# A change to a kernel

A Trainium2 kernel in raw Bass. Each change is traced through the code before it is run; then its result is given, and at the end why.

## The inputs

The reference program's inputs, by name, type and shape:

~~~text
L0_attn_x: float32 [8, 512, 256]
L0_attn_w_down_q: float32 [128, 256]
L0_attn_w_down_kv: float32 [128, 256]
L0_attn_w_up_q: float32 [1024, 128]
L0_attn_w_up_k: float32 [1024, 128]
L0_attn_w_up_v: float32 [1024, 128]
L0_attn_w_out: float32 [256, 1024]
L0_attn_ln_scale: float32 [256]
L0_attn_ln_bias: float32 [256]
L0_ffn_w1: float32 [1024, 256]
L0_ffn_b1: float32 [1024]
L0_ffn_w2: float32 [256, 1024]
L0_ffn_b2: float32 [256]
L1_attn_Wq: float32 [256, 256]
L1_attn_Wk: float32 [256, 256]
L1_attn_Wv: float32 [256, 256]
L1_attn_Wo: float32 [256, 256]
L1_ffn_Wg: float32 [256, 8]
L1_ffn_bg: float32 [8]
L1_ffn_W1: float32 [8, 256, 1024]
L1_ffn_b1: float32 [8, 1024]
L1_ffn_W2: float32 [8, 1024, 256]
L1_ffn_b2: float32 [8, 256]
~~~

## The kernel

This version passes the check below. Parts that the changes do not touch are left out, as marked.

~~~python
from contextlib import ExitStack
import numpy as np
import concourse.bass as bass
from concourse import mybir
F32 = mybir.dt.float32
F32R = mybir.dt.float32r
ALU = mybir.AluOpType
ACT = mybir.ActivationFunctionType
AX = mybir.AxisListType
P = 128
B, S, D = 8, 512, 256
T = B * S
NT = S // P
KC = D // P
H0, DH = 16, 64
NP = H0 // 2
FF = 1024
MC = FF // P
H1, DE = 16, 16
NE = 8
TT = T // P
TILE = 256
TB = TILE // P
MAX_TRIPS = T // TILE
CAP = T + TILE
DW = D + 16
WIDE = 2 * KC * FF + MC + D
# ... lines 28 to 30 left out
PE, DVE, ACTE, POOL = range(WORKERS)
class Stage:
# ... lines 33 to 37 left out
    def sb(self, name, shape, dt=F32):
        return self.ctx.enter_context(self.nc.sbuf_tensor(f"{self.name}_{name}", shape, dt))
    def bank(self, name, shape=(P, 512)):
        return self.ctx.enter_context(self.nc.psum_tensor(f"{self.name}_{name}", list(shape), F32))
    def lasting(self, name):
        return self.ctx.enter_context(self.nc.semaphore(f"{self.name}_{name}"))
    def sem(self, name):
        s = self.lasting(name)
        self.cleared.append(s)
        return s
    def meet(self, eng, worker):
        eng.sem_inc(self.arrived, 1)
        eng.wait_ge(self.go[worker], 1)
        eng.sem_clear(self.go[worker])
    def lead(self, eng, workers=WORKERS):
# ... lines 53 to 56 left out
        for go in self.go[:workers]:
            eng.sem_inc(go, 1)
def product(nc, out, l_hi, l_lo, r_hi, r_lo, start, stop, **kw):
    nc.tensor.matmul(out, l_lo, r_hi, start=start, stop=False, **kw)
    nc.tensor.matmul(out, l_hi, r_lo, start=False, stop=False, **kw)
    return nc.tensor.matmul(out, l_hi, r_hi, start=False, stop=stop, **kw)
def layer_norm(nc, dve, x, out, stats, mean_var, var_eps, std, rstd, shift, ready, done, root_done):
    sem, n = done
# ... lines 65 to 71 left out
    nc.vector.tensor_scalar(var_eps, mean_var[:, :, 1], EPS, None, ALU.add).then_inc(sem, 1)
# ... lines 73 to 78 left out
    for t in range(tiles):
        nc.vector.tensor_scalar(out[:, t, :], x[:, t, :], rstd[:, t:t + 1], shift[:, t:t + 1],
                                ALU.mult, ALU.add).then_inc(sem, 1)
# ... lines 82 to 88 left out
def stage_f(nc, x, w1_rows, w1_t, w2_t, b1, b2, wd_t, ln_sb, ident_d, part, latents):
    with ExitStack() as ctx:
        st = Stage(nc, ctx, "f")
        sb, bank, sem = st.sb, st.bank, st.sem
        ident = sb("ident", [P, P])
        ones = sb("ones", [P, P])
        b1_c = sb("b1_c", [P, MC])
        b2_row = sb("b2_row", [P, D])
        alpha1 = sb("alpha1", [P, MC])
        alpha2 = sb("alpha2", [P, 2, D])
        sign1 = sb("sign1", [P, KC, FF], F32R)
        sign2 = sb("sign2", [P, MC, D], F32R)
        w1r = sb("w1r", [P, MC, D])
        w1s = sb("w1s", [P, KC, FF])
        w2s = sb("w2s", [P, MC, D])
        w2abs = sb("w2abs", [P, MC, D])
# ... lines 105 to 114 left out
        g = sb("g", [P, MC, S])
        g_hi = sb("g_hi", [P, MC, S], F32R)
        g_lo = sb("g_lo", [P, MC, S], F32R)
# ... lines 118 to 127 left out
        pU = [bank(f"pU{i}") for i in range(3)]
        pY = [bank(f"pY{i}", (P, 2, D)) for i in range(2)]
# ... lines 130 to 156 left out
        y_done = sem("y_done")
# ... lines 158 to 160 left out
        with nc.Block() as block:
            @block.sync
            def _(sp):
                def one(sp, b, more):
                    sp.wait_ge(stored, 16)
                    sp.sem_clear(stored)
                    sp.sem_inc(out_free, 1)
# ... lines 168 to 181 left out
                sp.dma_start(b1_c[:], b1).then_inc(loaded, 16)
                sp.dma_start(b2_row[:], b2).then_inc(loaded, 16)
# ... lines 184 to 186 left out
                sp.sem_inc(stored, 16)
# ... lines 188 to 194 left out
            def _(pool):
# ... lines 196 to 199 left out
                nc.gpsimd.tensor_tensor(wd_lo[:], wd[:], wd_hi[:], ALU.subtract).then_inc(wd_split, 1)
                st.meet(pool, POOL)
                with pool.Fori(0, B) as b:
                    nc.gpsimd.tensor_tensor(base[:], x_t[:], xn[:], ALU.add).then_inc(base_done, 1)
                    for c in range(KC):
# ... lines 205 to 207 left out
                        nc.gpsimd.tensor_tensor(hT_lo[:, c, :], hT[:, c, :], hT_hi[:, c, :],
                                                ALU.subtract).then_inc(hT_split, 1)
                    pool.wait_ge(base_done, 1)
                    for t in range(NT):
                        nc.gpsimd.tensor_tensor(base[:, t, :], base[:, t, :], b2_row[:],
                                                ALU.add).then_inc(base_done, 1)
# ... lines 214 to 217 left out
            def _(act):
# ... lines 219 to 226 left out
                def one(more):
                    for m in range(MC):
                        act.wait_ge(up_done, m + 1)
                        for dst in (g, g_hi):
                            nc.scalar.activation(dst[:, m, :], pU[m % 3][:], ACT.Gelu, bias=b1_c[:, m:m + 1],
# ... lines 232 to 239 left out
                    act.wait_ge(gelu_done, 2 * MC)
# ... lines 241 to 255 left out
            def _(dve):
# ... lines 257 to 263 left out
                def x_low():
                    for c in range(KC):
                        dve.wait_ge(xT_hi_done, c + 1)
                        nc.vector.tensor_tensor(xT_lo[:, c, :], pX[c][:], xT_hi[:, c, :],
                                                ALU.subtract).then_inc(xT_lo_done, 1)
                    dve.wait_ge(xT_lo_done, KC)
                    dve.wait_ge(ln_step, 2 * LN_ALL)
                def one(more):
                    for c in range(KC):
                        dve.wait_ge(h_done, c + 1)
                        nc.vector.tensor_scalar(hT[:, c, :], pX[c][:], ln[:, 0, c:c + 1], ln[:, 1, c:c + 1],
                                                ALU.mult, ALU.add).then_inc(hT_f_done, 1)
                    for m in range(MC):
                        dve.wait_ge(gelu_done, 2 * m + 2)
                        nc.vector.tensor_tensor(g_lo[:, m, :], g[:, m, :], g_hi[:, m, :],
                                                ALU.subtract).then_inc(g_lo_done, 1)
                    for i in range(2):
                        dve.wait_ge(c_hi_done, i + 1)
                        nc.vector.tensor_tensor(c_parts[:, 2 + i, :], pX[i][:], c_parts[:, i, :],
                                                ALU.subtract).then_inc(c_lo_done, 1)
# ... lines 284 to 286 left out
                    for i in range(2):
                        dve.wait_ge(down_done, i + 1)
                        nc.vector.tensor_tensor(y[:, 2 * i:2 * i + 2, :], pY[i][:], alpha2[:],
                                                ALU.mult).then_inc(y_done, 1)
                    dve.wait_ge(base_done, 1 + NT)
                    dve.wait_ge(out_free, 1)
                    for i in range(2):
                        dve.wait_ge(y_done, i + 1)
                        nc.vector.tensor_tensor(out[:, 2 * i:2 * i + 2, :], y[:, 2 * i:2 * i + 2, :],
                                                base[:, 2 * i:2 * i + 2, :], ALU.add).then_inc(out_done, 1)
# ... lines 297 to 302 left out
                nc.vector.tensor_reduce(alpha1[:], w1r[:], AX.X, ALU.add,
# ... lines 304 to 307 left out
                for i in range(2):
                    nc.vector.tensor_scalar(alpha2[:, i, :], pY[0][:, 0, :], 1.0 / FF, None,
# ... lines 310 to 316 left out
            def _(pe):
                def transposes(src, done):
                    for c in range(KC):
                        for t in range(NT):
                            last = nc.tensor.transpose(pX[c][:, t * P:(t + 1) * P],
                                                       src[:, t, c * P:(c + 1) * P], ident[:])
                        last.then_inc(done, 1)
                def one(more):
                    transposes(h, h_done)
                    for m in range(MC):
                        if m >= 3:
                            pe.wait_ge(gelu_done, 2 * (m - 2))
                        for c in range(KC):
                            w = sign1[:, c, m * P:(m + 1) * P]
                            nc.tensor.matmul(pU[m % 3][:], w, xT_lo[:, c, :], start=(c == 0), stop=False)
                            last = nc.tensor.matmul(pU[m % 3][:], w, xT_hi[:, c, :], start=False,
# ... lines 333 to 335 left out
                    for i in range(2):
                        for c in range(KC):
                            cols = slice((2 * c + i) * P, (2 * c + i + 1) * P)
                            last = product(nc, pX[i][:], wd_hi[:, cols], wd_lo[:, cols],
                                           hT_hi[:, c, :], hT_lo[:, c, :], c == 0, c == KC - 1)
                        last.then_inc(c_done, 1)
                    for t in range(NT):
# ... lines 343 to 346 left out
                        for m in range(MC):
                            if t == 0:
                                pe.wait_ge(g_lo_done, m + 1)
                            for part_ in (g_lo, g_hi):
                                last = nc.tensor.matmul(pY[t // 2][:, t % 2, :], part_[:, m, t * P:(t + 1) * P],
                                                        sign2[:, m, :], start=(m == 0 and part_ is g_lo),
                                                        stop=(m == MC - 1 and part_ is g_hi))
# ... lines 354 to 363 left out
                for m in range(MC):
                    last = nc.tensor.matmul(pY[0][:, 0, :], ones[:], w2abs[:, m, :],
                                            start=(m == 0), stop=(m == MC - 1))
# ... lines 367 to 376 left out
def stage_a(nc, wq_t, wk_t, wv_t, wo_t, rope_c, rope_s, neg_blocks_d, ident_d, part, latents, inverses, x1):
    with ExitStack() as ctx:
        st = Stage(nc, ctx, "a")
        sb, sem = st.sb, st.lasting
# ... lines 381 to 393 left out
        w_split = sem("w_split")
# ... lines 395 to 418 left out
        with ExitStack() as ctx2:
            raw = {n: ctx2.enter_context(nc.sbuf_tensor(f"a_raw_{n}", [P, f], F32)) for n, (_, f) in names.items()}
            with nc.Block() as block:
                @block.sync
                def _(sp):
                    for n, (src, _) in names.items():
                        sp.dma_start(raw[n][:], src).then_inc(loaded, 16)
                    for dst, src in ((ident, ident_d), (neg_blocks, neg_blocks_d), (cos, rope_c), (sin, rope_s), (wo, wo_t)):
                        sp.dma_start(dst[:], src).then_inc(loaded, 16)
                @block.scalar
                def _(act):
                    act.wait_ge(loaded, 16 * (len(names) + 5))
                    for n in names:
                        nc.scalar.copy(w_hi[n][:], raw[n][:]).then_inc(w_split, 1)
                @block.vector
                def _(dve):
                    for i, n in enumerate(names):
                        dve.wait_ge(w_split, i + 1)
                        nc.vector.tensor_tensor(w_lo[n][:], raw[n][:], w_hi[n][:],
                                                ALU.subtract).then_inc(w_lo_done, 1)
# ... lines 439 to 453 left out
        RQ = 2
# ... lines 455 to 509 left out
        with nc.Block() as block:
            @block.sync
            def _(sp):
# ... lines 513 to 523 left out
                def swap(u):
# ... lines 525 to 527 left out
                    for i in range(4):
                        to, frm = slice(32 * i, 32 * i + 32), slice(32 * (i ^ 1), 32 * (i ^ 1) + 32)
# ... lines 530 to 561 left out
            def _(pe):
# ... lines 563 to 567 left out
                def queries_and_keys(u):
# ... lines 569 to 571 left out
                    cols = slice(P * p, P * p + P)
                    for j, w in enumerate("qk"):
                        last = product(nc, pair[:, j, :], w_hi[w][:, cols], w_lo[w][:, cols],
                                       c[:, j, :], c[:, 2 + j, :], True, True)
                    last.then_inc(done, 1)
                def values(b, half, i):
                    pair, done = begin("values", b, half, i)
                    pe.wait_ge(latents_in, 16 * (b + 1))
                    cols = slice(half * 512, half * 512 + 512)
                    for j in range(2):
                        ts = slice((2 * i + j) * P, (2 * i + j + 1) * P)
                        last = product(nc, pair[:, j, :], c[:, 1, ts], c[:, 3, ts], w_hi["v"][:, cols],
                                       w_lo["v"][:, cols], True, True)
                    last.then_inc(done, 1)
                def scores(u, t):
                    pair, done = begin("max", u, t)
                    pe.wait_ge(qk_hi_done, u + 1)
                    for h in range(2):
                        rows = slice(64 * h, 64 * h + 64)
# ... lines 591 to 598 left out
                def shifted(u, t):
# ... lines 600 to 604 left out
                    ks = slice(t * P, (t + 1) * P)
                    hi, lo = qk_hi[:, u % RQ, :, :], qk_lo[:, u % RQ, :, :]
                    for i, (k, q) in enumerate(((lo, hi), (hi, lo), (hi, hi))):
                        for h in range(2):
                            rows = slice(64 * h, 64 * h + 64)
# ... lines 610 to 612 left out
                    for h in range(2):
                        rows = slice(64 * h, 64 * h + 64)
# ... lines 615 to 637 left out
                def project_out(b, t):
                    pair, done = begin("out", b, t)
                    pe.wait_ge(norm_done, NP // 2 * (b + 1))
                    ts = slice(t * P, (t + 1) * P)
                    for p in range(NP):
                        last = nc.tensor.matmul(pair[:, 0, 0:D], att[:, (NP * b + p) % RA, ts], wo[:, p * D:(p + 1) * D],
# ... lines 644 to 678 left out
            def _(dve):
# ... lines 680 to 697 left out
                def invert(g, half):
                    cols = slice(half * S // 2, (half + 1) * S // 2)
# ... lines 700 to 703 left out
                def normalise(k):
                    dve.wait_ge(inv_in, 32 * (2 * k // GROUP + 1))
                    dve.wait_ge(att_out, 2 * k + 2)
                    two = slice(2 * k % RA, 2 * k % RA + 2)
# ... lines 708 to 710 left out
                def add_out(b, t):
                    pair, read = wait_filled(dve, "out", b, t)
                    dve.wait_ge(part_in, 16 * (b + 1))
                    nc.vector.tensor_tensor(x_t[:, t, :], pair[:, 0, 0:D], x_t[:, t, :], ALU.add).then_inc(read, 1)
# ... lines 715 to 743 left out
            def _(act):
# ... lines 745 to 749 left out
                def values(b, half, i):
# ... lines 751 to 758 left out
                    act.sem_inc(read, 1)
# ... lines 760 to 784 left out
            def _(pool):
                def rope(u):
                    pool.wait_ge(swapped_in, 64 * (u + 1))
                    wait_read(pool, "qk", u)
                    nc.gpsimd.tensor_tensor(by_cos[:, u % 2, :, :], by_cos[:, u % 2, :, :], swapped[:],
                                            ALU.add).then_inc(rope_done, 1)
                def qk_low(u):
# ... lines 792 to 794 left out
                    nc.gpsimd.tensor_tensor(qk_lo[:, u % RQ, :, :], by_cos[:, u % 2, :, :], qk_hi[:, u % RQ, :, :],
                                            ALU.subtract).then_inc(qk_lo_done, 1)
                def add_up(u, t):
# ... lines 798 to 804 left out
                    nc.gpsimd.tensor_tensor(total[:, u % 2, :, :], before, pr[:, n % RP, :, :],
                                            ALU.add).then_inc(summed, 1)
# ... lines 807 to 822 left out
def stage_b(nc, wq_t, wk_t, wvg_t, wo_t, bg, own2_d, causal_d, blocks_d, before_d, ident_d,
            lower_d, ids_d, starts_d, thresholds_d, weights, x1, out, dens, invs, rows, dispatch):
    with ExitStack() as ctx:
        st = Stage(nc, ctx, "b")
        sb, sem = st.sb, st.lasting
# ... lines 828 to 831 left out
        before = sb("before", [P, NE, NE])
# ... lines 833 to 837 left out
        raw = {n: sb(f"raw_{n}", [P, f]) for n, (_, f) in names.items()}
# ... lines 839 to 875 left out
        pad = sb("pad", [P, TB, DW])
# ... lines 877 to 880 left out
        trips = dispatch.trips
# ... lines 882 to 886 left out
        w_split = sem("w_split")
# ... lines 888 to 951 left out
        with nc.Block() as block:
            @block.sync
            def _(sp):
# ... lines 955 to 975 left out
                for n, (src, _) in names.items():
                    sp.dma_start(raw[n][:], src).then_inc(loaded, 16)
                for dst, src in ((ident, ident_d), (own2, own2_d), (causal, causal_d), (blocks, blocks_d),
                                 (before, before_d), (bg_row, bg), (wo, wo_t), (lower, lower_d), (ids, ids_d),
                                 (starts, starts_d), (thresholds, thresholds_d)):
                    sp.dma_start(dst[:], src).then_inc(loaded, 16)
                load(1)
                sp.dma_start(dispatch.raw[:], weights[0:P, :]).then_inc(padded, 16)
                for b in range(B + 1):
# ... lines 985 to 989 left out
                    if b == B - 1:
                        sp.wait_ge(counted, 4)
                        sp.dma_start(out[T:T + TILE, :].rearrange("(t p) d -> p t d", p=P), pad[:, :, 0:D]).then_inc(padded, 16)
                        for e in range(NE):
                            count = sp.value_load(counts[0:1, e:e + 1], min_val=0, max_val=T)
                            sp.dma_start(rows[bass.ds(count + e * CAP, TILE), :].rearrange("(t p) d -> p t d", p=P),
# ... lines 996 to 1000 left out
            def _(pe):
# ... lines 1002 to 1012 left out
                def project(w, b, out_c):
                    bank, done = begin(w, b, out_c)
                    wait_read(pe, "x", b, NC1 - 1)
                    for c in range(KC):
                        cols = slice(c * D + out_c * P, c * D + (out_c + 1) * P)
                        last = product(nc, bank[:], w_hi[w][:, cols], w_lo[w][:, cols], xT_hi[:, c, :], xT_lo[:, c, :],
                                       c == 0, c == KC - 1)
                    last.then_inc(done, 1)
                def values(b, t):
                    bank, done = begin("v", b, t)
                    ts = slice(t * P, (t + 1) * P)
                    for c in range(KC):
                        cols = slice(c * VG, (c + 1) * VG)
                        last = product(nc, bank[:, 0:VG], xT_hi[:, c, ts], xT_lo[:, c, ts], w_hi["v"][:, cols],
# ... lines 1027 to 1034 left out
                def scores(b, t):
                    n = NT * b + t
                    ts = slice(t * P, (t + 1) * P)
                    for c in range(NC1):
# ... lines 1039 to 1043 left out
                        for i in range(4):
                            rows = slice(32 * i, 32 * i + 32)
                            last = nc.tensor.matmul(pA[:, i, 2 * P * c:2 * P * (c + 1)].rearrange("p (o q) -> p o q", o=2),
                                                    kT[rows, b % 2, c, ts], q_own[rows, b % 2, c, :, ts],
# ... lines 1048 to 1134 left out
            def _(dve):
# ... lines 1136 to 1142 left out
                def x_low(b, c):
                    bank, read = wait_filled(dve, "x", b, c)
                    dve.wait_ge(xT_hi_done, NC1 * b + c + 1)
                    nc.vector.tensor_tensor(xT_lo[:, c, :], bank[:], xT_hi[:, c, :], ALU.subtract).then_inc(read, 1)
                def feature(w, b, c):
# ... lines 1148 to 1151 left out
                    nc.vector.scalar_tensor_tensor(out=(qT if w == "q" else kT)[:, b % 2, c, :], in0=bank[:], scalar=0.0,
                                                   in1=ex[:, c, :], op0=ALU.max, op1=ALU.add).then_inc(read, 1)
# ... lines 1154 to 1179 left out
                def normalise(b, t):
                    dve.wait_ge(inv_in, 64 * (b + 1))
                    ts = slice(t * P, (t + 1) * P)
                    nc.vector.tensor_tensor(o[:, b % 2, :, ts], o[:, b % 2, :, ts], inv_rows[:, :, ts],
                                            ALU.mult).then_inc(norm_done, 1)
                def add_out(b, t):
                    bank, read = wait_filled(dve, "out", b, t)
                    nc.vector.tensor_tensor(x_t[:, b % RX, t, :], bank[:, 0:D], x_t[:, b % RX, t, :],
                                            ALU.add).then_inc(read, 1)
                def over(m, shape):
                    return m[:].unsqueeze(2).to_broadcast(shape)
                def choose(b):
# ... lines 1192 to 1198 left out
                    step(1, nc.vector.tensor_tensor(lg[:], lg[:], bg_row[:].unsqueeze(1).to_broadcast(by_e), ALU.add))
                    step(2, nc.vector.tensor_reduce(top[:], lg[:], AX.X, ALU.max))
                    step(3, nc.vector.tensor_tensor(lg[:], lg[:], over(top, by_e), ALU.subtract))
                    dve.wait_ge(gate_exp, b + 1)
                    step(4, nc.vector.tensor_reduce(tot[:], gate[:], AX.X, ALU.add))
                    step(5, nc.vector.reciprocal(tot[:], tot[:]))
                    step(6, nc.vector.tensor_tensor(gate[:], gate[:], over(tot, by_e), ALU.mult))
                    for t in range(NT):
                        mine = gate[:, t, :].unsqueeze(2).to_broadcast([P, NE, NE])
                        others = gate[:, t, :].unsqueeze(1).to_broadcast([P, NE, NE])
                        es = slice(NE * t, NE * t + NE)
# ... lines 1210 to 1212 left out
                    for t in range(NT):
                        es = slice(NE * t, NE * t + NE)
                        last = nc.vector.tensor_tensor(same[:, es, :], same[:, es, :], before[:], ALU.mult)
                    step(8, last)
                    step(9, nc.vector.tensor_tensor(more[:], more[:], same[:], ALU.add))
                    step(10, nc.vector.tensor_reduce(rank[:].rearrange("p t e -> p (t e)"), more[:], AX.X, ALU.add))
                    step(11, nc.vector.tensor_scalar(first[:], rank[:], 0.5, None, ALU.is_lt))
                    step(12, nc.vector.tensor_scalar(sel[:], rank[:], 1.5, None, ALU.is_lt))
                def count_tiles():
# ... lines 1222 to 1226 left out
                    nc.vector.tensor_reduce(n_trips[:], above[:], AX.X, ALU.add).then_inc(counted, 1)
                    dve.wait_ge(counted, 3)
                    nc.vector.tensor_scalar(trips[:], n_trips[:], 1.0, None, ALU.add).then_inc(counted, 1)
# ... lines 1230 to 1238 left out
                for i, n in enumerate(names):
                    dve.wait_ge(w_split, i + 1)
                    nc.vector.tensor_tensor(w_lo[n][:], raw[n][:], w_hi[n][:], ALU.subtract).then_inc(w_lo_done, 1)
# ... lines 1242 to 1266 left out
            def _(act):
# ... lines 1268 to 1275 left out
                def exponential(w, b, c):
# ... lines 1277 to 1282 left out
                    nc.scalar.activation(ex[:, c, :], bank[:], ACT.Relu, scale=-1.0).then_inc(neg_done, 1)
# ... lines 1284 to 1326 left out
                for n in names:
                    nc.scalar.copy(w_hi[n][:], raw[n][:]).then_inc(w_split, 1)
# ... lines 1329 to 1331 left out
                norm_root(1)
                for b in range(B):
                    for t in range(NT):
                        if b + 1 < B:
                            make(b + 1, t)
                        if t == 1:
                            take_ranks(b)
                        take_out(b, t)
                    if b + 2 < B:
                        norm_root(b + 2)
            @block.gpsimd
            def _(pool):
                for dst, value in ((v, 1.0), (inv_rows, 0.0), (ones, 1.0), (pad, 0.0)):
                    nc.gpsimd.memset(dst[:], value).then_inc(fills, 1)
                nc.gpsimd.memset(xm[:, :, :, D:DW], 0.0).then_inc(fills, 1)
                pool.wait_ge(fills, 5)
                pool.wait_ge(loaded, 16 * (len(names) + 11))
                def own_queries(b):
                    for c in range(NC1):
                        wait_read(pool, "q", b, c)
                        if b >= 2:
                            pool.wait_ge(a_done, NT * (b - 1))
                        for i in range(2):
                            nc.gpsimd.tensor_scalar(q_own[:, b % 2, c, i, :], qT[:, b % 2, c, :], own2[:, i:i + 1], None,
                                                    ALU.mult).then_inc(q_own_done, 1)
                def add_state(b, t):
                    pool.wait_ge(state_out, (NT - 1) * b + t + 1)
                    if b >= 1:
                        pool.wait_ge(o_done, NT * (b - 1) + t + 2)
                    if t == 2:
                        pool.wait_ge(state_sum, (NT - 2) * b + 1)
                    nc.gpsimd.tensor_tensor(state[:, t, :, :, :], state[:, t - 1, :, :, :], part[:],
                                            ALU.add).then_inc(state_sum, 1)
                def add_chosen(b):
                    pool.wait_ge(gate_step, GATE * (b + 1))
                    if b >= 1:
                        wait_read(pool, "rank", b - 1)
                        nc.gpsimd.tensor_copy(prior[:, 0, :], prior[:, NT, :]).then_inc(prior_step, 1)
                    else:
                        nc.gpsimd.memset(prior[:, 0, :], 0.0).then_inc(prior_step, 1)
                    for t in range(NT):
                        pool.wait_ge(prior_step, (NT + 1) * b + t + 1)
                        nc.gpsimd.tensor_tensor(prior[:, t + 1, :], prior[:, t, :], sel[:, t, :], ALU.add).then_inc(prior_step, 1)
                def find_slots(b):
                    wait_read(pool, "rank", b)
                    if b >= 1:
                        pool.wait_ge(sent[(b - 1) % 2], 32 * NT * ((b - 1) // 2 + 1))
                    if b >= 2:
                        pool.wait_ge(sent[b % 2], 32 * NT * (b // 2))
                    def step(n, ins):
                        ins.then_inc(slot_step, 1)
                        pool.wait_ge(slot_step, SLOT * b + n)
                    step(1, nc.gpsimd.tensor_tensor(ranks[:, 0:NT, :], ranks[:, 0:NT, :], starts[:], ALU.add))
                    for i, chosen in enumerate((first, sel)):
                        step(2 + i, nc.gpsimd.tensor_tensor(place[:, i, :, :], ranks[:, 0:NT, :], chosen[:], ALU.mult))
                    for n, w in enumerate((4, 2, 1)):
                        step(4 + n, nc.gpsimd.tensor_tensor(place[:, :, :, 0:w], place[:, :, :, 0:w], place[:, :, :, w:2 * w], ALU.add))
                    step(7, nc.gpsimd.tensor_tensor(place[:, 1, :, 0], place[:, 1, :, 0], place[:, 0, :, 0], ALU.subtract))
                    step(8, nc.gpsimd.tensor_copy(slots[:], place[:, :, :, 0]))
                    nc.gpsimd.tensor_copy(xm[:, b % 2, :, D:D + 1], ids[:, NT * b:NT * b + NT].unsqueeze(2)).then_inc(slot_step, 1)
                    pool.wait_ge(slot_step, SLOT * b + SLOT)
                def send(b):
                    for t in range(NT):
                        for i in range(2):
                            pool.indirect_dma_start(out=rows, out_offset=bass.IndirectOffsetOnAxis(ap=slots[:, i, t:t + 1], axis=0),
                                                    in_=xm[:, b % 2, t, :], in_offset=None).then_inc(sent[b % 2], 16)
                nc.gpsimd.tensor_scalar(pad[:, :, D:D + 1], ids[:, 0:TB].unsqueeze(2), float(T), None, ALU.add).then_inc(fills, 1)
                pool.wait_ge(fills, 6)
                own_queries(0)
                for b in range(B):
                    add_chosen(b)
                    add_state(b, 1)
                    if b + 1 < B:
                        own_queries(b + 1)
                    find_slots(b)
                    add_state(b, 2)
                    send(b)
                for i in range(2):
                    pool.wait_ge(sent[i], 32 * NT * (B // 2))
def stage_c(nc, weights, ident_d, rows, out, dispatch):
# ... lines 1412 to 1424 stand in the diff
        raw1 = [r[:, slice(*parts[0])].rearrange("p (c f) -> p c f", f=FF) for r in raw]
        raw2 = [r[:, slice(*parts[1])].rearrange("p (m d) -> p m d", d=D) for r in raw]
        raw_b1 = [r[:, slice(*parts[2])] for r in raw]
        raw_b2 = [r[:, slice(*parts[3])] for r in raw]
        RH, LAG = 4, 3
        x_t = sb("x_t", [P, TB, DW])
# ... lines 1431 to 1438 stand in the diff
        pX = [st.bank(f"pX{c}", (P, TILE)) for c in range(KC)]
        pU = [st.bank(f"pU{i}", (P, TILE)) for i in range(RH)]
        pY = [st.bank(f"pY{t}", (P, D)) for t in range(TB)]
# ... lines 1442 to 1450 stand in the diff
        xT_hi_done = sem("xT_hi_done")
# ... lines 1452 to 1458 stand in the diff
        y_sent = sem("y_sent")
        ids_in = sem("ids_in")
        ids_done = sem("ids_done")
        def tiles_of(eng, e):
            return eng.value_load(trips[0:1, e:e + 1], min_val=1, max_val=MAX_TRIPS)
        def row_of(e, i):
            return nc.s_assert_le(i, MAX_TRIPS - 1) * TILE + e * CAP
        def seen(eng, s, n):
            eng.wait_ge(s, n)
            eng.sem_clear(s)
        with nc.Block() as block:
            @block.sync
            def _(sp):
                def load(at):
# ... lines 1473 to 1481 stand in the diff
                    if e + 1 < NE:
                        load_weights(e + 1)
                    with sp.Fori(0, tiles_of(sp, e)) as i:
                        load(row_of(e, i))
                load(0)
            @block.tensor
            def _(pe):
                def transposes():
                    seen(pe, x_in, 16)
                    for c in range(KC):
                        for t in range(TB):
                            last = nc.tensor.transpose(pX[c][:, t * P:(t + 1) * P], x_t[:, t, c * P:(c + 1) * P], ident[:])
                        last.then_inc(xT_done, 1)
                def up(w, m):
                    for c in range(KC):
                        cols = slice(m * P, (m + 1) * P)
                        last = product(nc, pU[m % RH][:], w1_hi[w][:, c, cols], w1_lo[w][:, c, cols], xT_hi[:, c, :],
# ... lines 1499 to 1509 stand in the diff
                transposes()
                for e in range(NE):
                    w = e % 2
# ... lines 1513 to 1529 stand in the diff
                    for c in range(KC):
                        act.wait_ge(xT_done, c + 1)
                        nc.scalar.copy(xT_hi[:, c, :], pX[c][:]).then_inc(xT_hi_done, 1)
                    act.sem_clear(xT_done)
# ... lines 1534 to 1549 stand in the diff
                def x_low():
                    for c in range(KC):
                        dve.wait_ge(xT_hi_done, c + 1)
                        if c == KC - 1:
                            dve.sem_clear(xT_hi_done)
                        nc.vector.tensor_tensor(xT_lo[:, c, :], pX[c][:], xT_hi[:, c, :],
                                                ALU.subtract).then_inc(xT_lo_done, 1)
# ... lines 1557 to 1572 stand in the diff
                            dve.wait_ge(down_done, t + 1)
                            if t == TB - 1:
                                dve.sem_clear(down_done)
                            nc.vector.tensor_tensor(y[:, t, :], pY[t][:], b2_row[w][:], ALU.add).then_inc(y_done, 1)
            @block.gpsimd
# ... lines 1578 to 1590 stand in the diff
                                   allow_slow_non_contiguous=True).then_inc(ids_in, 16)
                    pool.wait_ge(ids_in, 16)
                    pool.wait_ge(y_done, 1)
                    nc.gpsimd.tensor_copy(ids[:], ids_f[:]).then_inc(ids_done, 1)
                    seen(pool, ids_done, 1)
                    for t in range(TB):
                        if t == TB - 1:
                            seen(pool, y_done, TB)
                        pool.indirect_dma_start(out=out, out_offset=bass.IndirectOffsetOnAxis(ap=ids[:, t:t + 1], axis=0),
                                                in_=y[:, t, :], in_offset=None, compute_op=ALU.add).then_inc(y_sent, 16)
                    pool.wait_ge(y_sent, 16 * TB)
                    for s in (ids_in, y_sent):
                        pool.dma_reset(range(s.num, s.num + 1))
                        pool.sem_clear(s)
                    pool.sem_inc(y_free, 1)
                for e in range(NE):
                    if e + 1 < NE:
# ... lines 1608 to 1613 stand in the diff
    c, s = np.cos(freqs), np.sin(freqs)
    return (np.ascontiguousarray(np.concatenate([c, c, c, c])).astype(np.float32),
            np.ascontiguousarray(np.concatenate([s, -s, s, -s])).astype(np.float32))
def neg_blocks():
    m = np.zeros((P, NT, P), np.float32)
    for h in range(2):
        for t in range(NT):
            m[DH * h + t, t, :] = -1.0
    return m
def by_group(m):
    w = np.zeros((4, CL, 4, m.shape[1]), np.float32)
    for g in range(4):
        for j in range(4):
            h = 8 * (g // 2) + 2 * j + g % 2
            w[j, :DE, g, :] = m[DE * h:DE * h + DE]
    return w.reshape(P, 4, m.shape[1])
def lay_out(a):
    even, odd = np.arange(0, DH, 2), np.arange(1, DH, 2)
    rows = (DH * np.arange(H0)[:, None] + np.concatenate([even, odd])[None]).ravel()
    by_chunk = lambda m: m.reshape(-1, P, m.shape[-1]).transpose(1, 0, 2).reshape(P, -1)
    down = np.stack([a["L0_attn_w_down_q"], a["L0_attn_w_down_kv"]])
    cos, sin = rope_tables()
    return {
        "x": a["L0_attn_x"].reshape(T, D),
        "w1_rows": a["L0_ffn_w1"],
        "w1_t": a["L0_ffn_w1"].T,
        "w2_t": a["L0_ffn_w2"].T,
        "b1": a["L0_ffn_b1"].reshape(MC, P).T,
        "b2": np.broadcast_to(a["L0_ffn_b2"], (P, D)),
        "ident_d": np.eye(P, dtype=np.float32),
        "wd_t": down.reshape(2, P, KC, P).transpose(3, 2, 0, 1).reshape(P, -1),
        "wq_t": a["L0_attn_w_up_q"][rows].T,
        "wk_t": a["L0_attn_w_up_k"][rows].T,
        "wv_t": a["L0_attn_w_up_v"].T,
        "wo_t": by_chunk(a["L0_attn_w_out"].T),
        "ln_sb": np.stack([a["L0_attn_ln_scale"].reshape(KC, P), a["L0_attn_ln_bias"].reshape(KC, P)]).transpose(2, 0, 1),
        "rope_c": cos,
        "rope_s": sin,
        "neg_blocks": neg_blocks(),
        "l1_wq": by_chunk(a["L1_attn_Wq"].T),
        "l1_wk": by_chunk(a["L1_attn_Wk"].T),
        "l1_wvg": by_chunk(np.concatenate([a["L1_attn_Wv"].T, a["L1_ffn_Wg"]], 1)),
        "l1_wo": by_group(a["L1_attn_Wo"].T),
        "bg": np.broadcast_to(a["L1_ffn_bg"], (P, NE)),
        "own2_d": np.repeat(np.tile(np.eye(2, dtype=np.float32), (4, 1)), DE, axis=0),
        "causal_d": np.triu(np.ones((P, P), np.float32)),
        "blocks_d": np.repeat(np.repeat(np.eye(8, dtype=np.float32), DE, axis=0)[:, :, None], CL, axis=2),
        "weights": np.concatenate([
            a["L1_ffn_W1"].reshape(NE, KC, P, FF).transpose(0, 2, 1, 3).reshape(NE, P, -1),
            a["L1_ffn_W2"].reshape(NE, MC, P, D).transpose(0, 2, 1, 3).reshape(NE, P, -1),
            a["L1_ffn_b1"].reshape(NE, MC, P).transpose(0, 2, 1),
            np.broadcast_to(a["L1_ffn_b2"][:, None, :], (NE, P, D))], 2).reshape(NE * P, WIDE),
        "ids": np.arange(T, dtype=np.float32).reshape(TT, P).T,
        "starts": np.broadcast_to(CAP * np.arange(NE, dtype=np.float32), (P, NT, NE)),
        "thresholds": np.broadcast_to(TILE * np.arange(1, MAX_TRIPS, dtype=np.float32), (P, NE, MAX_TRIPS - 1)),
        "lower_d": np.triu(np.ones((P, P), np.float32), 1),
        "before_d": np.broadcast_to(np.tril(np.ones((NE, NE)), -1).astype(np.float32), (P, NE, NE)),
    }
class Dispatch:
    def __init__(self, nc, ctx):
        self.trips = ctx.enter_context(nc.sbuf_tensor("d_trips", [P, NE], mybir.dt.int32))
        self.raw = ctx.enter_context(nc.sbuf_tensor("d_raw", [P, WIDE], F32))
SCRATCH = {"part": (T, D), "x1": (T + S, D), "latents": ((B + 1) * P, 4 * S), "inverses": (2, 2, GROUP, S),
           "dens": (2, 4, 4 * S), "invs": (2, 4, 4 * S), "rows": (NE * CAP, DW)}
def program(nc, aps):
    def of(names):
        return [aps[n] for n in names.split()]
    stage_f(nc, *of("x w1_rows w1_t w2_t b1 b2 wd_t ln_sb ident_d part latents"))
    stage_a(nc, *of("wq_t wk_t wv_t wo_t rope_c rope_s neg_blocks ident_d part latents inverses x1"))
    with ExitStack() as ctx:
        dispatch = Dispatch(nc, ctx)
        stage_b(nc, *of("l1_wq l1_wk l1_wvg l1_wo bg own2_d causal_d blocks_d before_d ident_d lower_d ids starts "
                        "thresholds weights x1 out dens invs rows"), dispatch)
        stage_c(nc, *of("weights ident_d rows out"), dispatch)
def kernel(**inputs):
    import concourse.bacc as bacc
    from concourse.bass_utils import run_bass_kernel_spmd
    arrays = {n: np.ascontiguousarray(v) for n, v in lay_out({k: np.asarray(v) for k, v in inputs.items()}).items()}
    nc = bacc.Bacc("TRN2", target_bir_lowering=False, num_devices=1)
    aps = {n: nc.dram_tensor(f"in_{n}", a.shape, F32, kind="ExternalInput").ap() for n, a in arrays.items()}
    for n, shape in SCRATCH.items():
        aps[n] = nc.dram_tensor(f"mid_{n}", shape, F32, kind="Internal").ap()
    aps["out"] = nc.dram_tensor("out_x", (T + TILE, D), F32, kind="ExternalOutput").ap()
# ... lines 1697 to 1699 left out
~~~

## The check

Each version is built for the chip and then run in the instruction-level simulator with its race detector on. The run must end, and the outputs must be finite and agree with the reference within bounds. A version can fail by a data race, a semaphore race, a deadlock, NaN or inf, wrong values, a read of memory that it has not written, or a refusal by the build. The simulator fills memory that was never written with NaN and refuses most reads of bytes that still belong to an earlier tile.

## Change 1, to the kernel above

~~~diff
--- before.py
+++ after.py
@@ -1412,13 +1412,11 @@
     with ExitStack() as ctx:
         st = Stage(nc, ctx, "c")
         sb, sem = st.sb, st.lasting
-        trips = dispatch.trips
-        raw = [dispatch.raw, sb("raw", [P, WIDE])]
+        trips, RW = dispatch.trips, 3
+        raw = [dispatch.raw] + [sb(f"raw{i}", [P, WIDE]) for i in range(1, RW)]
         ident = sb("ident", [P, P])
         w1_hi = [sb(f"w1_hi{i}", [P, KC, FF], F32R) for i in range(2)]
         w1_lo = [sb(f"w1_lo{i}", [P, KC, FF], F32R) for i in range(2)]
-        w2_hi = [sb(f"w2_hi{i}", [P, MC, D], F32R) for i in range(2)]
-        w2_lo = [sb(f"w2_lo{i}", [P, MC, D], F32R) for i in range(2)]
         b1_c = [sb(f"b1_c{i}", [P, MC]) for i in range(2)]
         b2_row = [sb(f"b2_row{i}", [P, D]) for i in range(2)]
         parts = ((0, KC * FF), (KC * FF, 2 * KC * FF), (2 * KC * FF, 2 * KC * FF + MC), (2 * KC * FF + MC, WIDE))
@@ -1431,8 +1429,6 @@
         xT_hi = sb("xT_hi", [P, KC, TILE], F32R)
         xT_lo = sb("xT_lo", [P, KC, TILE], F32R)
         h = sb("h", [P, RH, TILE])
-        h_hi = sb("h_hi", [P, RH, TILE], F32R)
-        h_lo = sb("h_lo", [P, RH, TILE], F32R)
         y = sb("y", [P, TB, D])
         ids_f = sb("ids_f", [P, TB])
         ids = sb("ids", [P, TB], mybir.dt.int32)
@@ -1442,9 +1438,10 @@
         ident_in = sem("ident_in")
         first_hi = sem("first_hi")
         first_lo = sem("first_lo")
-        raw_in = [sem(f"raw_in{i}") for i in range(2)]
+        raw_in = [sem(f"raw_in{i}") for i in range(RW)]
         w_split = sem("w_split")
         splits = sem("splits")
+        experts_done = sem("experts_done")
         x_in = sem("x_in")
         x_free = sem("x_free")
         xT_done = sem("xT_done")
@@ -1452,7 +1449,6 @@
         xT_lo_done = sem("xT_lo_done")
         up_done = [sem(f"up_done{i}") for i in range(RH)]
         relu_done = [sem(f"relu_done{i}") for i in range(RH)]
-        h_lo_done = [sem(f"h_lo_done{i}") for i in range(RH)]
         down_done = sem("down_done")
         y_done = sem("y_done")
         y_free = sem("y_free")
@@ -1473,9 +1469,9 @@
                     seen(sp, x_free, 1)
                     sp.dma_start(x_t[:], rows[bass.ds(at, TILE), :].rearrange("(t p) d -> p t d", p=P)).then_inc(x_in, 16)
                 def load_weights(e):
-                    if e >= 2:
-                        sp.wait_ge(splits, e - 1)
-                    sp.dma_start(raw[e % 2][:], weights[e * P:(e + 1) * P, :]).then_inc(raw_in[e % 2], 16)
+                    if e >= RW:
+                        sp.wait_ge(experts_done, e - RW + 1)
+                    sp.dma_start(raw[e % RW][:], weights[e * P:(e + 1) * P, :]).then_inc(raw_in[e % RW], 16)
                 sp.dma_start(ident[:], ident_d).then_inc(ident_in, 16)
                 sp.sem_inc(x_free, 1)
                 for e in range(NE):
@@ -1499,11 +1495,10 @@
                                        xT_lo[:, c, :], c == 0, c == KC - 1)
                     last.then_inc(up_done[m % RH], 1)
                 def down(w, m):
-                    seen(pe, h_lo_done[m % RH], 1)
+                    seen(pe, relu_done[m % RH], 1)
                     for t in range(TB):
-                        ts = slice(t * P, (t + 1) * P)
-                        last = product(nc, pY[t][:], h_hi[:, m % RH, ts], h_lo[:, m % RH, ts], w2_hi[w][:, m, :],
-                                       w2_lo[w][:, m, :], m == 0, m == MC - 1)
+                        last = nc.tensor.matmul(pY[t][:], h[:, m % RH, t * P:(t + 1) * P], raw2[w][:, m, :],
+                                                start=(m == 0), stop=(m == MC - 1))
                         if m == MC - 1:
                             last.then_inc(down_done, 1)
                 pe.wait_ge(ident_in, 16)
@@ -1513,17 +1508,17 @@
                     if e:
                         pe.wait_ge(splits, e)
                     else:
-                        pe.wait_ge(first_lo, 2)
+                        pe.wait_ge(first_lo, 1)
                     with pe.Fori(0, tiles_of(pe, e)):
                         seen(pe, xT_lo_done, KC)
                         for m in range(MC):
                             up(w, m)
                             if m >= LAG:
-                                down(w, m - LAG)
+                                down(e % RW, m - LAG)
                             if m == MC - 3:
                                 transposes()
                         for m in range(MC - LAG, MC):
-                            down(w, m)
+                            down(e % RW, m)
             @block.scalar
             def _(act):
                 def x_high():
@@ -1534,16 +1529,16 @@
                     act.sem_inc(x_free, 1)
                 nc.scalar.copy(w1_hi[0][:], raw1[0]).then_inc(first_hi, 1)
                 x_high()
-                for dst, src in ((w2_hi[0], raw2[0]), (b1_c[0], raw_b1[0]), (b2_row[0], raw_b2[0])):
+                for dst, src in ((b1_c[0], raw_b1[0]), (b2_row[0], raw_b2[0])):
                     nc.scalar.copy(dst[:], src).then_inc(first_hi, 1)
+                act.wait_ge(first_hi, 3)
                 for e in range(NE):
                     w = e % 2
                     with act.Fori(0, tiles_of(act, e)):
                         for m in range(MC):
                             seen(act, up_done[m % RH], 1)
-                            for dst in (h, h_hi):
-                                nc.scalar.activation(dst[:, m % RH, :], pU[m % RH][:], ACT.Relu,
-                                                     bias=b1_c[w][:, m:m + 1]).then_inc(relu_done[m % RH], 1)
+                            nc.scalar.activation(h[:, m % RH, :], pU[m % RH][:], ACT.Relu,
+                                                 bias=b1_c[w][:, m:m + 1]).then_inc(relu_done[m % RH], 1)
                         x_high()
             @block.vector
             def _(dve):
@@ -1557,16 +1552,11 @@
                 dve.wait_ge(first_hi, 1)
                 nc.vector.tensor_tensor(w1_lo[0][:], raw1[0], w1_hi[0][:], ALU.subtract).then_inc(first_lo, 1)
                 x_low()
-                dve.wait_ge(first_hi, 4)
-                nc.vector.tensor_tensor(w2_lo[0][:], raw2[0], w2_hi[0][:], ALU.subtract).then_inc(first_lo, 1)
+                dve.wait_ge(first_hi, 3)
                 dve.sem_inc(y_free, 1)
                 for e in range(NE):
                     w = e % 2
                     with dve.Fori(0, tiles_of(dve, e)):
-                        for m in range(MC):
-                            seen(dve, relu_done[m % RH], 2)
-                            nc.vector.tensor_tensor(h_lo[:, m % RH, :], h[:, m % RH, :], h_hi[:, m % RH, :],
-                                                    ALU.subtract).then_inc(h_lo_done[m % RH], 1)
                         x_low()
                         seen(dve, y_free, 1)
                         for t in range(TB):
@@ -1578,13 +1568,13 @@
             def _(pool):
                 def split(e):
                     w = e % 2
-                    pool.wait_ge(raw_in[w], 16 * ((e + 1) // 2))
-                    for dst, src in ((b1_c, raw_b1), (b2_row, raw_b2), (w1_hi, raw1), (w2_hi, raw2)):
-                        nc.gpsimd.tensor_copy(dst[w][:], src[w]).then_inc(w_split, 1)
-                    pool.wait_ge(w_split, 4)
-                    for dst, src, hi in ((w1_lo, raw1, w1_hi), (w2_lo, raw2, w2_hi)):
-                        nc.gpsimd.tensor_tensor(dst[w][:], src[w], hi[w][:], ALU.subtract).then_inc(w_split, 1)
-                    seen(pool, w_split, 6)
+                    r = e % RW
+                    pool.wait_ge(raw_in[r], 16 * (e // RW + (r > 0)))
+                    for dst, src in ((b1_c, raw_b1), (b2_row, raw_b2), (w1_hi, raw1)):
+                        nc.gpsimd.tensor_copy(dst[w][:], src[r]).then_inc(w_split, 1)
+                    pool.wait_ge(w_split, 3)
+                    nc.gpsimd.tensor_tensor(w1_lo[w][:], raw1[r], w1_hi[w][:], ALU.subtract).then_inc(w_split, 1)
+                    seen(pool, w_split, 4)
                     pool.sem_inc(splits, 1)
                 def send(at):
                     pool.dma_start(ids_f[:], rows[bass.ds(at, TILE), D:D + 1].rearrange("(t p) o -> p (t o)", p=P),
@@ -1608,6 +1598,7 @@
                         split(e + 1)
                     with pool.Fori(0, tiles_of(pool, e)) as i:
                         send(row_of(e, i))
+                    pool.sem_inc(experts_done, 1)
 def rope_tables():
     inv_freq = 1.0 / 10000.0 ** (np.arange(0, DH, 2, dtype=np.float32) / DH)
     freqs = np.outer(np.arange(S, dtype=np.float32), inv_freq)[:, (2 * np.arange(32)) % 32].T
~~~

### Trace

1. The diff, hunk by hunk.
   - Buffers: `raw` grows from two slots to `RW` = 3. `w2_hi` and `w2_lo` (two each), `h_hi` and `h_lo` go.
   - Semaphores: `raw_in` grows to three, `experts_done` is new, and `h_lo_done` goes.
   - SP: `load_weights(e)` waits `experts_done >= e - RW + 1` for e >= 3 and fills `raw[e % RW]`.
   - PE: `down` waits `relu_done[m % RH]` and runs one fp32 matmul of `h` by `raw2[e % RW]` into `pY[t]`. The wait for expert 0 is `first_lo` 1.
   - ACT: `first_hi` now totals 3 with an added wait, and there is one Relu per m instead of two.
   - DVE: the `w2_lo` split and the whole `h_lo` loop go.
   - Pool: `split` uses `r = e % RW`, four `w_split` steps, and `sem_inc(experts_done, 1)` after each expert.

2. Space. `WIDE` = 4096 + 8 + 256 = 4360 floats, so one more raw slot costs 17440 bytes. Four w2 buffers of 8192 bytes and two h buffers of 4096 bytes leave, 40960 bytes in all. The total shrinks.

3. Is the new matmul legal? `h` is declared F32 and `raw2` is a view of an F32 tile, both in SBUF. The stationary slice is 128 columns, and the output is [128, 256] fp32, 1 KiB in one bank. `start=(m == 0)` and `stop=(m == MC - 1)` frame one group per `pY[t]`. Stage f multiplies F32 `ones` by F32 `w2abs` in the same way.

4. Are the `raw_in` counts right? The wait is 16 * (e // 3 + (r > 0)). For e=1 it is 16 on slot 1, for e=2 16 on slot 2, and for e=3 16 on slot 0, whose expert 0 data came from stage b. For e=4 it is 32 on slot 1; for e=6, 32 on slot 0; for e=7, 48 on slot 1. Each equals the number of loads issued to that slot times 16.

5. Can a load overwrite a raw slot in use? Load 3 into slot 0 waits `experts_done >= 1`. Pool raises it after its sends for expert 0, each past `seen(pool, y_done, TB)`. `y_done` follows `down_done`, placed on the last `down` matmul for each t, and the Trainium skill states that matmuls complete in program order. The PE reads of slot 0 are therefore finished. The ACT and DVE reads of slot 0 precede them through `first_hi` and `first_lo`.

6. Could the later load wait hang? At iteration e, SP waits for experts 0 to e-2. The last tile of e-2 needs only the transposes of the first tile of e-1, and SP issued all loads of e-1 in its previous iteration. `split(e-1)` needs weights that were requested at iteration e-2. No cycle appears.

7. Startup counts. ACT raises `first_hi` for `w1_hi`, `b1_c` and `b2_row`, three in all, so the ACT and DVE waits for 3 are met. DVE raises `first_lo` once, after `first_hi` 1, and PE waits for 1. In `split`, three copies then one subtract give 4, matching `seen(pool, w_split, 4)`.

8. Is `h` overwritten early? ACT writes slot 0 for m=4 after `up_done[0]` from `up(4)`. PE issues `down(0)` at m=3, before `up(4)`, so its read is complete. For the next tile, m=0 follows `down(5)` to `down(7)`, and slot 0 was last read by `down(4)` at m=7. This holds.

9. Is `pU` overwritten early? `up(4)` follows the wait of `down(0)` on `relu_done[0]`, raised by the only Relu that reads that bank. At a tile boundary, `down(4)` to `down(7)` have waited for all four banks. `relu_done` is cleared by PE before the later `up` that allows the next increment.

10. Removed block, first wait. DVE's `seen(dve, relu_done[m % RH], 2)` also kept `x_low` behind all ups of the tile. Does `xT_lo` now race? `x_low` waits `xT_hi_done`; ACT raises it in `x_high`, after its loop has seen all eight `up_done` values. The PE reads of `xT_lo` by `up(7)` are complete by then, so ACT's order replaces the removed wait.

11. Removed block, second effect: `pY`. DVE's body for tile i is now `x_low()` for tile i+1, `seen(dve, y_free, 1)`, then the adds from `pY[t]`. What holds PE's `down` at m=0 of tile i+1 behind those adds? In the old code `down` waited `h_lo_done`, raised by DVE in its next trip, after the adds of tile i on DVE's strict FIFO. Now it waits `relu_done[0]`, raised by ACT.

12. The path of PE through tile 1, by hand. PE ends tile 0 with `down(7)`, raising `down_done` to 1 and 2. It then meets `seen(pe, xT_lo_done, KC)`, which DVE satisfied in `x_low`, before the `pY` adds. `up(0)` to `up(3)` need only `xT` and free `pU` banks. ACT answers `up_done[0]` with a Relu and raises `relu_done[0]`. PE then runs `down(0)` with `start=True` into `pY[0]`, then `pY[1]`. No link in this chain comes after DVE's reads of tile 0.

13. Does another wait close it? At an expert change PE waits `splits >= e`, and `split(e)` stands before pool's sends of expert e-1, so it proves nothing about that expert's last tile. `transposes()` waits `x_in`, fed through `x_free` from ACT. `y_free` holds DVE, not PE; if pool's send is slow, DVE can still be waiting there while PE overwrites. PE's loop is wholly printed and has no other wait. Each expert has at least one trip (`min_val=1`), so the second tile always occurs. The access is unordered on every run.

14. Does `down_done` suffer too? PE may raise it for tile 1 at m=7 while DVE has not yet cleared tile 0's count, with no order between them. That comes four or more m steps after the first unordered write to `pY`.

15. Weighing. The raw ring, the counts, `h`, `pU` and `xT_lo` hold. The certain fault is that PE's first `down` of the second tile writes `pY` unordered with DVE's reads for the first. The Trainium skill also warns that TensorE and VectorE on one bank and quadrant collide. The unordered `down_done` clear ranks second, and wrong values would only follow from these. The forecast is a data race on `pY`.

Verdict before the run: it fails with a data race (chance of passing: 4 in 100).

### Result

The version failed with a data race.

~~~text
PsumBankConflict: PSUM bank conflict (core 0): PE WRITE(c_pY0) and the earlier DVE READ(c_pY0) both use PSUM bank 6, partitions 0-31, and nothing orders them: the earlier instruction is DVE instruction #1428 and engine PE is only synchronized with DVE instructions through #1427.
Prior Instruction I-17320 : DVE TensorTensor wait:S[c_down_done]>=1 out=[dt.float32@c_y_set:[[512, 128], [1, 256]]] in=[dt.float32@c_pY0_set:[[256, 128], [1, 256]], dt.float32@c_b2_row0_set:[[256, 128], [1, 256]]] op=AluOpType.add  update:S[c_y_done]++1
Current Instruction I-16110 :  PE Matmult out=[dt.float32@c_pY0_set:[[256, 128], [1, 256]]] in=[dt.float32@d_raw_set+2048:[[4360, 128], [1, 256]], dt.float32@c_h_set:[[1024, 128], [1, 128]]] start_tensor_calc=True stop_tensor_calc=False tile_size=(128, 128) tile_position=(0, 0) 
~~~

## Trying a fix

Steps 11 to 13 found this: `down` for m=0 of the next tile writes `c_pY0`, bank 6, while DVE's add, #1428, is unordered; PE knows DVE only through #1427. Ending `x_low` after the adds lets PE's existing `xT_lo_done` wait cover them, with step 14's clear.

~~~diff
--- before.py
+++ after.py
@@ -1558,5 +1558,4 @@
                     w = e % 2
                     with dve.Fori(0, tiles_of(dve, e)):
-                        x_low()
                         seen(dve, y_free, 1)
                         for t in range(TB):
@@ -1565,4 +1564,5 @@
                                 dve.sem_clear(down_done)
                             nc.vector.tensor_tensor(y[:, t, :], pY[t][:], b2_row[w][:], ALU.add).then_inc(y_done, 1)
+                        x_low()
             @block.gpsimd
             def _(pool):
~~~

PE's `seen(pe, xT_lo_done, KC)` now follows both `pY` reads and the `down_done` clear on DVE's in-order stream. Counts and space stay as they were. The new risk is a cycle through `y_free`, but the awaited send belongs to the preceding tile and needs nothing from the next one; the split before an expert's first send needs only weights already allowed to load. A second fault that the first one hid is the main remaining doubt. Chance of passing: 88 in 100.

The patched version passed the check.

The pass confirms that ending `x_low()` after the adds orders `down` at m = 0 behind them. It was not run on a chip. The order is real but wider than needed: PE's first ups of the next tile, which do not touch `pY`, now wait for the adds and for `y_free` too. That overlap is given up. A wait in `down` at m = 0, on a semaphore raised after the adds complete, would keep it.

## Why change 1 failed

The rule comes from the message and from the Trainium skill's PSUM page: two engines on one bank and quadrant need ordering. In the passing kernel that order came from `h_lo_done`, which DVE raised in its next trip, behind the adds, and for which `down` waited; `relu_done` comes from ACT and carries no such order. A chip could collide there, or lose sums if `y_free` comes late (not run).

The trace in hindsight. The forecast was right. Steps 11 to 13 decided it and hold: the loss of `h_lo_done`, the run through tile 1, and the search for another closing wait. The result confirms the unordered `pY` pair. It leaves the second fault of step 14, the unordered `down_done` clear, not shown by a run of its own. The code supports that fault, and the patched version does not have it, because DVE clears `down_done` before the `x_low()` that lets PE into the next tile.

To carry over. When a split stage between two engines is removed, list every later access its semaphore also ordered, here the DVE reads of the PSUM accumulator before PE restarts it for the next tile.
